# A change to a kernel

A Trainium2 kernel in raw Bass. Each change is traced through the code before it is run; then its result is given, and at the end why.

## The inputs

From the reference program:

~~~python
kernel_name = 'mk_adaln_d1_jaxref_r8_dee7d3'
~~~

The reference program's inputs, by name, type and shape:

~~~text
L0_attn_hidden_states: float32 [16, 256, 256]
L0_attn_wq_a: float32 [192, 256]
L0_attn_q_norm_w: float32 [192]
L0_attn_wq_b: float32 [3072, 192]
L0_attn_wkv_a: float32 [128, 256]
L0_attn_kv_norm_w: float32 [64]
L0_attn_wkv_b: float32 [4096, 64]
L0_attn_wo: float32 [256, 2048]
L0_ffn_router_weight: float32 [256]
L0_ffn_router_bias: float32 [1]
L0_ffn_w1: float32 [256, 1024]
L0_ffn_b1: float32 [1024]
L0_ffn_w2: float32 [1024, 256]
L0_ffn_b2: float32 [256]
L0_c: float32 [16, 256]
L0_wmod: float32 [256, 1536]
~~~

## The kernel

This version passes the check below. Parts that the changes do not touch are left out, as marked.

~~~python
from contextlib import ExitStack
import numpy as np
import concourse.bass as bass
from concourse import mybir
F32 = mybir.dt.float32
F32R = mybir.dt.float32r
ACT = mybir.ActivationFunctionType
ALU = mybir.AluOpType
P = 128
B, S, D = 16, 256, 256
NH, QL, KL, DR, DN, DV = 16, 192, 64, 64, 128, 128
DFF = 1024
NT = S // P
KD = D // P
NP = NH // 2
NG = NP // 4
WA = QL + KL + DR
KW1 = QL - P
SCORE = 3 * P
NF = DFF // P
SCALE = float(DN + DR) ** -0.5
# ... lines 22 to 29 stand in the diff
                w1, b1, w2, b2, c, wmod, ident_in, mask_in, rope_rows, rope_tokens, out):
    mod_rows = nc.dram_tensor("mod_rows", (B, 4 * D), F32, kind="Internal").ap()
    with ExitStack() as ctx:
        def sb(name, shape, dt=F32, own=ctx):
            return own.enter_context(nc.sbuf_tensor(name, shape, dt))
        def sem(name):
            return ctx.enter_context(nc.semaphore(name))
        banks = ctx.enter_context(nc.psum_tensor("bank", [P, 8, 512], F32))
        bank = [banks[:, i, :] for i in range(8)]
        x_sb = sb("x_sb", [P, B * NT * D])
        ident = sb("ident", [P, P])
        mod_t = sb("mod_t", [P, 4 * B])
# ... lines 42 to 61 left out
        qn_t0 = sb("qn_t0", [P, B * S])
        qn_t1 = sb("qn_t1", [P, B * S])
# ... lines 64 to 90 left out
        a_ctx = ExitStack()
# ... lines 92 to 97 left out
        key_t = sb("key_t", [P, B * S], F32, a_ctx)
        lat = sb("lat", [P, B * NT * KL], F32, a_ctx)
        late = B // 2 * S
# ... lines 101 to 134 stand in the diff
        scored = sb("scored", [P, 2, 2, SCORE], F32, a_ctx)
        row_min = sb("row_min", [P, 2, 4], F32, a_ctx)
# ... lines 137 to 143 stand in the diff
        a_ctx.close()
        w1_nat = qn_t0[:, 0:KD * DFF]
# ... lines 146 to 157 left out
        ld_small = sem("ld_small")
        ld_first = sem("ld_first")
# ... lines 160 to 165 left out
        ld_rope = sem("ld_rope")
        ld_x = [sem(f"ld_x{n}") for n in range(len(GROUPS))]
        mod_stored = sem("mod_stored")
# ... lines 169 to 174 left out
        s_wa_t = sem("s_wa_t")
        s_wa_sb = sem("s_wa_sb")
        s_modt = sem("s_modt")
        mod_t_done = sem("mod_t_done")
        s_mod = sem("s_mod")
        s_mod_sb = sem("s_mod_sb")
        mod_out_done = sem("mod_out_done")
        s_wo_t = sem("s_wo_t")
        s_wo_sb = sem("s_wo_sb")
        s_wout = sem("s_wout")
        s_wout_hi = sem("s_wout_hi")
        s_wout_free = sem("s_wout_free")
        s_wq = sem("s_wq")
        s_wq_hi = sem("s_wq_hi")
        s_wq_lo = sem("s_wq_lo")
# ... lines 190 to 198 left out
        p_norm = sem("p_norm")
        p_tq = sem("p_tq")
        p_tk = sem("p_tk")
        p_kq = sem("p_kq")
        p_kk = sem("p_kk")
# ... lines 204 to 219 left out
        a_pv = sem("a_pv")
        a_ohi = sem("a_ohi")
        a_olo = sem("a_olo")
        a_out = sem("a_out")
        a_gated = sem("a_gated")
        gated_free = sem("gated_free")
# ... lines 226 to 252 left out
        def leave(eng, own):
            eng.sem_inc(left[own], 1)
        def enter(eng, own, n):
            for e, s in left.items():
                if e != own:
                    eng.wait_ge(s, n)
# ... lines 259 to 261 left out
            return w[:, 2 * g * D:2 * g * D + 2 * D]
# ... lines 263 to 277 stand in the diff
            mod_in = wmod.rearrange("(k p) n -> p k n", p=P)
# ... lines 279 to 300 stand in the diff
            sp.dma_start(b2_row[:, :], b2.rearrange("(a n) -> a n", a=1).broadcast_to([P, D])).then_inc(ld_ffn_small, 16)
            sp.dma_start(rw_row[:, :], router_w.rearrange("(a n) -> a n", a=1).broadcast_to([P, D])).then_inc(ld_ffn_small, 16)
            sp.dma_start(rb_col[:, 0:1], router_b.rearrange("(a n) -> a n", a=1).broadcast_to([P, 1])).then_inc(ld_ffn_small, 16)
            sp.wait_ge(s_wq, NP)
            sp.dma_start(wmod_late, mod_in[:, :, 2 * D:6 * D]).then_inc(ld_mod_late, 16)
# ... lines 306 to 317 stand in the diff
            sp.dma_start(gate_a[:, :], mod_rows[0:1, 0:D].broadcast_to([P, D])).then_inc(gate_loaded, 16)
            with sp.Fori(1, B) as b:
                sp.wait_ge(a_gated, b)
                sp.dma_start(gate_a[:, :], mod_rows[bass.ds(b, 1), 0:D].broadcast_to([P, D])).then_inc(gate_loaded, 16)
            leave(sp, "sync")
            sp.wait_ge(q_split, 2 * B)
            sp.dma_start(w1_nat.rearrange("p (k n) -> p k n", k=KD), w1.rearrange("(k p) n -> p k n", p=P)).then_inc(ld_ffn[0], 16)
            sp.dma_start(w2_nat.rearrange("p (k n) -> p k n", k=NF), w2.rearrange("(k p) n -> p k n", p=P)).then_inc(ld_ffn[1], 16)
            def next_h(b, slot):
                sp.wait_ge(f_h2, b + 1)
                load_h(b + 2, slot)
            def next_g(b, slot):
                sp.wait_ge(f_gated, b + 1)
                load_g(b + 2, slot)
            def store(b, slot):
                sp.wait_ge(f_done, b + 1)
# ... lines 334 to 346 left out
            for slot in range(2):
                sp.wait_ge(stored[slot], 16 * (B // 2))
        @block.tensor
        def _(pe):
# ... lines 351 to 356 left out
            def later(b, n):
                return not isinstance(b, int) or b >= n
            pe.wait_ge(ld_ident, 16)
            pe.wait_ge(ld_c, 16)
# ... lines 361 to 372 stand in the diff
                for k in range(KD):
# ... lines 374 to 379 stand in the diff
                    pe.wait_ge(exp_c, 1)
# ... lines 381 to 388 left out
            def project_x(n, t):
                pe.wait_ge(p_hsb, n + 1)
                if n < 2:
                    pe.wait_ge(s_wa_sb, KD)
                else:
                    pe.wait_ge(p_rows, n - 1)
                for k in range(KD):
                    c0 = k * S + t * P
                    last = mm(bank[2 + 2 * (n % 2) + t][:, 0:WA], h_t[:, n % 2, c0:c0 + P], wa_t[:, k * WA:k * WA + WA],
                              start=(k == 0), stop=(k == KD - 1))
# ... lines 399 to 428 stand in the diff
                    h, t = 2 * n + j // 2, j % 2
                    last = nc.tensor.transpose(to[:, j * P:j * P + P], wo_nat[t][:, h * P:h * P + P], ident[:, :])
                last.then_inc(s_wo_t, 1)
            def head_queries(n, to):
                pe.wait_ge(ld_heads, 16 * 9)
                pe.wait_ge(kv_scaled, n + 1)
                if n == 0:
                    pe.wait_ge(mod_t_done, 1)
# ... lines 437 to 443 left out
                nc.tensor.transpose(to[0:KW1, 3 * P:4 * P], wqp_nat[:, n, P:QL], ident[:, :]).then_inc(s_wq, 1)
            def head_outputs(n, to):
# ... lines 446 to 449 left out
                last.then_inc(s_wout, 1)
            def absorb(b, place):
                n, kind, to = absorbed(b, place)
                if kind == 0:
                    turn_wo(n, to)
                if kind == 1:
                    head_queries(n, to)
                if kind == 2:
                    head_outputs(n, to)
            def modulation(n):
                pe.wait_ge(ld_mod_late, 16)
                if n == 0:
                    pe.wait_ge(s_wout_free, NP)
                else:
                    pe.wait_ge(s_mod_sb, n)
                for k in range(KD):
# ... lines 466 to 494 stand in the diff
                if later(b, 1) or p >= 1:
# ... lines 496 to 530 left out
            def weigh(b, g):
                n2 = NG * b + g
                if g == 0:
# ... lines 534 to 539 stand in the diff
                    for k, (c0, n) in enumerate(((0, S), (S, P))):
                        for j in range(2):
                            last = mm(bank[5 + i // 2][64 * j:64 * j + 64, (i % 2) * S + S - n:(i % 2) * S + S], lat_now[:, k * KL:k * KL + KL],
                                      pt[:, i, j, c0:c0 + n], start=(i % 2 == 0 and k == 0), stop=(k == NT - 1), skip_group_check=True)
                last.then_inc(a_pv, 1)
# ... lines 545 to 552 stand in the diff
                        last = three(bank[7][:, t * D:t * D + D], (o_hi[:, i * S + t * P:i * S + t * P + P], o_lo[:, i * S + t * P:i * S + t * P + P]),
                                     (wout_hi[:, w], wout_lo[:, w]), g == 0 and half == 0 and i == 0 and t == 0,
# ... lines 555 to 593 left out
            def up_first(g):
# ... lines 595 to 602 stand in the diff
            attention(B - 1, last=True)
# ... lines 604 to 643 left out
        def _(dve):
            v = nc.vector
            step = [0]
            carried = [0]
            def link(ins):
                step[0] += 1
                ins.then_inc(vec_step, 1)
                dve.wait_ge(vec_step, step[0])
# ... lines 652 to 654 left out
            dve.wait_ge(exp_c, 1)
# ... lines 656 to 666 stand in the diff
                v.tensor_tensor(tok_gap[:, c], even[:, :, 1], odd[:, :, 1], ALU.subtract)
                link(v.tensor_tensor(tok_m2[:, c], even[:, :, 2], odd[:, :, 2], ALU.add))
# ... lines 669 to 673 left out
            def shift(i):
                c = slice(*GROUPS[i])
                dve.wait_ge(rstd_done, i + 1)
                link(v.scalar_tensor_tensor(out=tok_shift[:, c], in0=tok_mean[:, c], scalar=-0.5, in1=tok_rstd[:, c],
                                            op0=ALU.mult, op1=ALU.mult))
            def normed(n):
                if n >= 2:
                    dve.wait_ge(p_ht, n - 1)
                for t in range(NT):
                    g = n * NT + t
                    last = v.tensor_scalar(xhat[:, n % 2, t * D:t * D + D], x_sb[:, g * D:g * D + D],
                                           tok_rstd[:, g:g + 1], tok_shift[:, g:g + 1], ALU.mult, ALU.add)
                last.then_inc(p_xhat, 1)
            def rows(n):
                s = n % 2
                dve.wait_ge(p_rms, n + 1)
                if n == 0:
                    dve.wait_ge(ld_small, 48)
                if n >= 2:
                    dve.wait_ge(p_tk, n - 1)
                src = banks[:, 2 + 2 * s:4 + 2 * s, :]
# ... lines 695 to 699 left out
                v.tensor_tensor(keys[:, s, :, 0:KL], src[:, :, QL:QL + KL], r[:, :, 1:2].broadcast_to([P, NT, KL]), ALU.mult)
                v.tensor_tensor(kr_cos[:, s, :, :], src[:, :, r0:r2], rope_tok[:, :, 0:DR], ALU.mult)
# ... lines 702 to 707 stand in the diff
                    dve.wait_ge(s_wq_hi, n + 1)
                    w = slice(n * 256, n * 256 + 256)
                    v.scalar_tensor_tensor(out=wq_lo0[:, w], in0=src[:, 0:256], scalar=qw[:, 0:1], in1=wq_hi0[:, w].bitcast(F32),
                                           op0=ALU.mult, op1=ALU.subtract)
                    v.scalar_tensor_tensor(out=wq_hl1[KW1:P, w], in0=src[0:KW1, 256:512], scalar=qw[0:KW1, 1:2],
                                           in1=wq_hl1[0:KW1, w].bitcast(F32), op0=ALU.mult, op1=ALU.subtract).then_inc(s_wq_lo, 1)
                if kind == 2:
                    dve.wait_ge(s_wout_hi, n + 1)
                    w = slice(n * D, n * D + D)
                    v.tensor_tensor(wout_lo[:, w], src[:, 0:D], wout_hi[:, w].bitcast(F32), ALU.subtract).then_inc(s_wout_free, 1)
# ... lines 718 to 724 stand in the diff
                    v.tensor_scalar(gate_sign[:, 0, n * D:n * D + D], g, 0.0, 2.0, ALU.is_ge, ALU.mult)
# ... lines 726 to 766 stand in the diff
                                     (q_lo1[0:KW1, :], qn_t1[0:KW1, bass.ds(b * S, S)], q_hi1[0:KW1, :]))[part]
                v.tensor_tensor(to, full, rounded.bitcast(F32), ALU.subtract).then_inc(q_split, 1)
# ... lines 769 to 780 left out
            def rotate(b, p):
                u = NP * b + p
                dve.wait_ge(a_qgen, u + 1)
                if not isinstance(b, int) or u >= 2:
                    dve.wait_ge(a_query, u - 1)
                src = bank[0][:, S:2 * S]
                v.tensor_tensor(pe_cos[:, p % 2, :], src, rope[:, 0:S], ALU.mult)
                v.stream_shuffle(pe_rot[:, p % 2, :], src, SWAP16).then_inc(a_rot, 1)
# ... lines 789 to 815 left out
            def attention(b, first=False, last=False):
                for p in range(NP):
# ... lines 818 to 841 left out
                        gate(b - 1, 0)
# ... lines 843 to 849 stand in the diff
            def variance(b):
                if isinstance(b, int) and b == B - 1:
                    dve.wait_ge(gated_free, B + 1)
# ... lines 853 to 880 left out
            def split_h(b):
                dve.wait_ge(f_hhi, b + 1)
                v.tensor_tensor(h2_lo[:, :], bank[0 if isinstance(b, int) and b == 0 else 6][:, :], h2_hi[:, :].bitcast(F32), ALU.subtract).then_inc(f_hsplit, 1)
            def split_act(b, g):
                dve.wait_ge(f_act, (NF // 2) * b + g + 1)
# ... lines 886 to 895 stand in the diff
            attention(B - 1, last=True)
# ... lines 897 to 948 left out
            dve.wait_ge(f_w, NF)
# ... lines 950 to 956 stand in the diff
            dve.wait_ge(f_rout, 1)
# ... lines 958 to 968 left out
        def _(act):
            a = nc.scalar.activation
            act.dma_start(c_nat[:, :], c).then_inc(ld_c, 16)
            act.dma_start(rope_tok[:, :, :], rope_tokens.rearrange("(t p) n -> p t n", p=P)).then_inc(ld_small, 16)
            act.dma_start(qw[:, 0:1], q_norm_w[0:P].rearrange("(p a) -> p a", a=1)).then_inc(ld_small, 16)
            act.dma_start(qw[0:KW1, 1:2], q_norm_w[P:QL].rearrange("(p a) -> p a", a=1)).then_inc(ld_small, 16)
            act.wait_ge(s_c_t, 1)
            a(exp_t[:, :], bank[0][:, 0:KD * B], ACT.Exp, scale=-1.0).then_inc(exp_c, 1)
            for k in range(KD):
                act.wait_ge(s_wa_t, k + 1)
                a(wa_t[:, k * WA:k * WA + WA], bank[1 + k][:, 0:WA], ACT.Copy).then_inc(s_wa_sb, 1)
            def modulated(n):
                act.wait_ge(p_ht, n + 1)
                if n == 0:
                    act.wait_ge(mod_t_done, 1)
                if n >= 2:
                    act.wait_ge(p_proj, 2 * (n - 1))
                for k in range(KD):
                    last = a(h_t[:, n % 2, k * S:k * S + S], bank[0][:, k * S:k * S + S], ACT.Identity,
                             bias=mod_t[:, k * B + n:k * B + n + 1], scale=mod_t[:, (2 + k) * B + n:(2 + k) * B + n + 1])
                last.then_inc(p_hsb, 1)
            def squares(n, t):
# ... lines 991 to 996 left out
                src = bank[2 + 2 * s + t]
                a(sq_junk[:, t, 0:QL], src[:, 0:QL], ACT.Square, scale=float(QL) ** -0.5, accum_out=sumsq[:, s, 2 * t:2 * t + 1])
                a(sq_junk[:, t, QL:QL + KL], src[:, QL:QL + KL], ACT.Square, scale=float(KL) ** -0.5,
                  accum_out=sumsq[:, s, 2 * t + 1:2 * t + 2]).then_inc(p_sq, 1)
            def keep_q(n):
# ... lines 1002 to 1017 stand in the diff
                    act.wait_ge(s_wo_t, n + 1)
                    if n >= 2:
                        act.wait_ge(s_wout, n - 1)
                    a(wo_t[:, n % 2, :], src[:, :], ACT.Copy).then_inc(s_wo_sb, 1)
                if kind == 1:
                    act.wait_ge(s_wq, n + 1)
                    w = slice(n * 256, n * 256 + 256)
                    a(wq_hi0[:, w], src[:, 0:256], ACT.Copy, scale=qw[:, 0:1])
                    a(wq_hl1[0:KW1, w], src[0:KW1, 256:512], ACT.Copy, scale=qw[0:KW1, 1:2]).then_inc(s_wq_hi, 1)
# ... lines 1027 to 1056 stand in the diff
                    last = a(q_hi0[:, :], qn_t0[:, src], ACT.Copy)
                else:
                    a(q_hi1[0:KW1, :], qn_t1[0:KW1, src], ACT.Copy)
                    last = a(q_hi1[KW1:P, :], qn_t1[0:KW1, src], ACT.Copy)
                last.then_inc(q_hi_done, 1)
# ... lines 1062 to 1067 stand in the diff
                u = NP * b + p
                act.wait_ge(a_rot, u + 1)
                if not isinstance(b, int) or u >= 2:
                    act.wait_ge(a_score, 2 * (u - 1))
                src = bank[0]
                a(query[0:64, p % 2, 0:S], src[0:64, 0:S], ACT.Copy)
                a(query[64:128, p % 2, S:2 * S], src[64:128, 0:S], ACT.Copy).then_inc(a_latq, 1)
# ... lines 1075 to 1085 left out
            def keep_pt(b, p):
# ... lines 1087 to 1090 left out
                a(pt[:, p % 4, 1, :], bank[4][:, 0:SCORE], ACT.Copy).then_inc(a_pt[1], 1)
# ... lines 1092 to 1103 stand in the diff
            def group(b, p, lag):
# ... lines 1105 to 1129 left out
            def round_h(b, first=False):
# ... lines 1131 to 1133 left out
                a(h2_hi[:, :], bank[0 if first else 6][:, :], ACT.Copy).then_inc(f_hhi, 1)
            def high_w(n):
                g = n % (NF // 2)
                if n < NF // 2:
# ... lines 1138 to 1149 stand in the diff
            attention(B - 1, last=True)
# ... lines 1151 to 1172 left out
            def router(b, slot):
                act.wait_ge(f_rout, b + 1)
                if not isinstance(b, int) or b >= 2:
                    act.wait_ge(f_mixed, b - 1)
# ... lines 1177 to 1183 stand in the diff
                for slot in range(2):
# ... lines 1185 to 1189 left out
        def _(pool):
            g = nc.gpsimd
            step = [0]
            def link(ins):
                step[0] += 1
                ins.then_inc(pool_step, 1)
                pool.wait_ge(pool_step, step[0])
            pool.dma_start(kw_row[:, :], kv_norm_w.rearrange("(a n) -> a n", a=1).broadcast_to([P, KL])).then_inc(ld_kwr, 16)
            g.memset(half_neg[:, :], -0.5)
            link(g.memset(rms_eps[:, :], RMS_EPS))
            def token_rstd(i):
                c = slice(*GROUPS[i])
                pool.wait_ge(var_done, i + 1)
                g.tensor_tensor(tok_rstd[:, c], tok_var[:, c], half_neg[:, c], ALU.pow).then_inc(rstd_done, 1)
            def scale_kv(n):
                if n == 0:
                    pool.wait_ge(ld_kwr, 16)
                    pool.wait_ge(ld_kv, 16)
                part = wkv_nat[:, 4 * n:4 * n + 4, :]
                g.tensor_tensor(part, part, kw_row[:, :].rearrange("p (a c) -> p a c", a=1).broadcast_to([P, 4, KL]),
                                ALU.mult).then_inc(kv_scaled, 1)
            def rms(n):
                s = n % 2
                pool.wait_ge(p_sq, 2 * n + 2)
                link(g.tensor_tensor(rms_var[:, s, :], sumsq[:, s, :], rms_eps[:, :], ALU.add))
                if n >= 2:
                    pool.wait_ge(p_rows, n - 1)
                g.tensor_tensor(rms_r[:, s, :], rms_var[:, s, :], half_neg[:, 0:2 * NT], ALU.pow).then_inc(p_rms, 1)
            def finish_keys(n):
                s = n % 2
                pool.wait_ge(p_rows, n + 1)
                g.tensor_copy(lat[:, n * NT * KL:n * NT * KL + NT * KL].rearrange("p (t c) -> p t c", t=NT), keys[:, s, :, 0:KL])
                for t in range(NT):
                    def runs(a):
                        return a.rearrange("p (h g j) -> p h g j", h=2, g=2)
# ... lines 1225 to 1248 stand in the diff
                g.tensor_tensor(pe_rot[:, p % 2, :], pe_rot[:, p % 2, :], rope[:, S:2 * S], ALU.mult).then_inc(pool_step, 1)
                pool.wait_ge(pool_step, 2 * u + base_u + 1)
                pool.wait_ge(a_latq, u + 1)
                g.tensor_tensor(query[0:64, p % 2, S:2 * S], pe_rot[0:64, p % 2, :], pe_cos[0:64, p % 2, :], ALU.add).then_inc(pool_step, 1)
                pool.wait_ge(pool_step, 2 * u + base_u + 2)
                g.tensor_tensor(query[64:128, p % 2, 0:S], pe_rot[64:128, p % 2, :], pe_cos[64:128, p % 2, :], ALU.add).then_inc(a_query, 1)
                pool.wait_ge(a_query, u + 1)
            def normalise(b, p):
# ... lines 1257 to 1259 left out
                for t, (c0, n) in enumerate(((0, P), (P, S))):
                    part = probs[:, p % 2, :, c0:c0 + n]
# ... lines 1262 to 1280 left out
            def add_out(b):
                pool.wait_ge(a_gated, b + 1)
                rows = x_sb[:, bass.ds(b * NT * D, NT * D)]
                g.tensor_tensor(rows, rows, gated[:, :], ALU.add).then_inc(gated_free, 1)
                pool.wait_ge(gated_free, b + 2)
            def attention(b, first=False, last=False):
                for p in range(NP):
# ... lines 1288 to 1299 left out
                    if last and p == 4:
# ... lines 1301 to 1307 stand in the diff
            attention(B - 1, last=True)
# ... lines 1309 to 1332 left out
            scale_rows(1, 1, 1)
# ... lines 1334 to 1340 stand in the diff
            two_steps(B // 2 - 2)
# ... lines 1342 to 1346 left out
def shape_constants():
# ... lines 1348 to 1353 left out
    rows = np.stack([np.concatenate([cos[:, d], sin[:, d] if half else -sin[:, d]]) for half, d in row])
# ... lines 1355 to 1371 left out
~~~

## The check

Each version is built for the chip and then run in the instruction-level simulator with its race detector on. The run must end, and the outputs must be finite and agree with the reference within bounds. A version can fail by a data race, a semaphore race, a deadlock, NaN or inf, wrong values, a read of memory that it has not written, or a refusal by the build. The simulator fills memory that was never written with NaN and refuses most reads of bytes that still belong to an earlier tile.

## Change 1, to the kernel above

~~~diff
--- before.py
+++ after.py
@@ -22,8 +22,8 @@
 LN_EPS, RMS_EPS = 1e-5, 1e-6
 MASKED = -3.0e38
 SWAP16 = [(i + 16) % 32 for i in range(32)]
-GROUPS = [(0, 4), (4, 8), (8, 16), (16, 24), (24, 32)]
-FIRST, EACH = 3, 4
+GROUPS = [(0, 2), (2, 4), (4, 8), (8, 16), (16, 24), (24, 32)]
+FIRST, EACH = 4, 4
 DONE = FIRST + 3 * NP // EACH
 RUNS = [(half, g) for g in range(2) for half in range(2)]
 def adaln_layer(nc, x, wq_a, q_norm_w, wq_b, wkv_a, kv_norm_w, wkv_b, wo, router_w, router_b,
@@ -101,34 +101,37 @@
         wo_nat = (qn_t0[:, late:], qn_t1[:, late:])
         wkv_nat = key_t[:, late:].rearrange("p (h c) -> p h c", c=KL)
         wmod_late = wqn_nat[:, :, :].rearrange("p h r -> p (h r)")[:, 0:KD * 4 * D].rearrange("p (k n) -> p k n", k=KD)
-        s_ctx = ExitStack()
-        wa_t = sb("wa_t", [P, KD * WA], F32, s_ctx)
-        wqa_nat = sb("wqa_nat", [P, 2, D], F32, s_ctx)
-        wkva_nat = sb("wkva_nat", [P, D], F32, s_ctx)
-        wmod_nat = sb("wmod_nat", [P, KD, 2 * D], F32, s_ctx)
-        qw = sb("qw", [P, 2], F32, s_ctx)
-        kw_row = sb("kw_row", [P, KL], F32, s_ctx)
-        wo_t = sb("wo_t", [P, 2, 2 * D], F32, s_ctx)
-        mod_nat = sb("mod_nat", [B, 4 * D], F32, s_ctx)
-        gate_sign = sb("gate_sign", [B, 2, 2 * D], F32, s_ctx)
-        gate_abs = sb("gate_abs", [B, 2 * D], F32, s_ctx)
-        mod_out = sb("mod_out", [B, 4 * D], F32, s_ctx)
-        xhat = sb("xhat", [P, 2, NT * D], F32, s_ctx)
-        h_t = sb("h_t", [P, 2, KD * S], F32, s_ctx)
-        sq_junk = sb("sq_junk", [P, NT, QL + KL], F32, s_ctx)
-        sumsq = sb("sumsq", [P, 2, 2 * NT], F32, s_ctx)
-        rms_var = sb("rms_var", [P, 2, 2 * NT], F32, s_ctx)
-        rms_r = sb("rms_r", [P, 2, 2 * NT], F32, s_ctx)
-        qn = sb("qn", [P, 2, NT * QL], F32, s_ctx)
-        keys = sb("keys", [P, 2, NT, P], F32, s_ctx)
-        kr_cos = sb("kr_cos", [P, 2, NT, DR], F32, s_ctx)
-        kr_sin = sb("kr_sin", [P, 2, NT, DR], F32, s_ctx)
-        s_ctx.close()
         q_hi0 = sb("q_hi0", [P, S], F32R, a_ctx)
         q_lo0 = sb("q_lo0", [P, S], F32R, a_ctx)
         q_hi1 = sb("q_hi1", [P, S], F32R, a_ctx)
         q_lo1 = sb("q_lo1", [P, S], F32R, a_ctx)
         key_sw = sb("key_sw", [P, 2 * S], F32, a_ctx)
+        s_ctx = ExitStack()
+        qn = sb("qn", [P, 2, NT * QL], F32, s_ctx)
+        keys = sb("keys", [P, 2, NT, P], F32, s_ctx)
+        kr_cos = sb("kr_cos", [P, 2, NT, DR], F32, s_ctx)
+        kr_sin = sb("kr_sin", [P, 2, NT, DR], F32, s_ctx)
+        sq_junk = sb("sq_junk", [P, NT, QL + KL], F32, s_ctx)
+        sumsq = sb("sumsq", [P, 2, 2 * NT], F32, s_ctx)
+        rms_var = sb("rms_var", [P, 2, 2 * NT], F32, s_ctx)
+        rms_r = sb("rms_r", [P, 2, 2 * NT], F32, s_ctx)
+        wa_t = sb("wa_t", [P, KD * WA], F32, s_ctx)
+        qw = sb("qw", [P, 2], F32, s_ctx)
+        kw_row = sb("kw_row", [P, KL], F32, s_ctx)
+        wo_t = sb("wo_t", [P, 2, 2 * D], F32, s_ctx)
+        xhat = sb("xhat", [P, 2, NT * D], F32, s_ctx)
+        h_t = sb("h_t", [P, 2, KD * S], F32, s_ctx)
+        e_ctx = ExitStack()
+        wqa_nat = sb("wqa_nat", [P, 2, D], F32, e_ctx)
+        wkva_nat = sb("wkva_nat", [P, D], F32, e_ctx)
+        wmod_nat = sb("wmod_nat", [P, KD, 2 * D], F32, e_ctx)
+        e_ctx.close()
+        mod_nat = sb("mod_nat", [B, 4 * D], F32, s_ctx)
+        gate_sign = sb("gate_sign", [B, 2, 2 * D], F32, s_ctx)
+        gate_abs = sb("gate_abs", [B, 2 * D], F32, s_ctx)
+        mod_out = sb("mod_out", [B, 4 * D], F32, s_ctx)
+        s_ctx.close()
+        pt = sb("pt", [P, 4, 2, SCORE], F32, a_ctx)
         query = sb("query", [P, 2, 2 * S], F32, a_ctx)
         pe_cos = sb("pe_cos", [P, 2, S], F32, a_ctx)
         pe_rot = sb("pe_rot", [P, 2, S], F32, a_ctx)
@@ -137,7 +140,6 @@
         probs = sb("probs", [P, 2, 2, SCORE], F32, a_ctx)
         row_sum = sb("row_sum", [P, 2, 4], F32, a_ctx)
         row_inv = sb("row_inv", [P, 2, 4], F32, a_ctx)
-        pt = sb("pt", [P, 4, 2, SCORE], F32, a_ctx)
         lat_now = sb("lat_now", [P, NT * KL], F32, a_ctx)
         o_hi = sb("o_hi", [P, 2 * S], F32R, a_ctx)
         o_lo = sb("o_lo", [P, 2 * S], F32R, a_ctx)
@@ -263,15 +265,14 @@
         def absorbed(b, place):
             k = (b - FIRST) * EACH + place
             return (k // 3, k % 3, bank[6 + k % 2]) if FIRST <= b < DONE else (0, None, None)
+        def key_bank(n):
+            return bank[1 if FIRST <= n + 1 < DONE else 6]
         def last_batches(b, n):
             return isinstance(b, int) and b + n >= B
         block = ctx.enter_context(nc.Block())
         @block.sync
         def _(sp):
             sp.dma_start(ident[:, :], ident_in).then_inc(ld_ident, 16)
-            sp.dma_start(wqa_nat[:, 0, :], wq_a[0:P, :]).then_inc(ld_first, 16)
-            sp.dma_start(wqa_nat[0:KW1, 1, :], wq_a[P:QL, :]).then_inc(ld_first, 16)
-            sp.dma_start(wkva_nat[:, :], wkv_a).then_inc(ld_first, 16)
             x_rows = x.rearrange("b (t p) d -> p (b t) d", p=P)
             out_rows = out.rearrange("b (t p) d -> p (b t) d", p=P)
             x_tiles = x_sb[:, :].rearrange("p (n d) -> p n d", d=D)
@@ -279,22 +280,25 @@
             def load_x(i):
                 n0, n1 = GROUPS[i]
                 sp.dma_start(x_tiles[:, n0:n1, :], x_rows[:, n0:n1, :]).then_inc(ld_x[i], 16)
+            load_x(0)
             sp.dma_start(wmod_nat[:, :, :], mod_in[:, :, 0:2 * D]).then_inc(ld_mod, 16)
-            load_x(0)
-            load_x(1)
+            sp.dma_start(wqa_nat[:, 0, :], wq_a[0:P, :]).then_inc(ld_first, 16)
+            sp.dma_start(wqa_nat[0:KW1, 1, :], wq_a[P:QL, :]).then_inc(ld_first, 16)
+            sp.dma_start(wkva_nat[:, :], wkv_a).then_inc(ld_first, 16)
+            for i in range(1, 4):
+                load_x(i)
             heads = wq_b.rearrange("(h d) r -> d h r", d=DN + DR)
             for t in range(NT):
                 sp.dma_start(wo_nat[t], wo[t * P:t * P + P, :]).then_inc(ld_wo, 16)
             sp.dma_start(wkv_nat, wkv_b.rearrange("(h d) c -> d h c", d=P)).then_inc(ld_kv, 16)
-            load_x(2)
             sp.dma_start(wqn_nat[:, :, :], heads[0:DN, :, :]).then_inc(ld_heads, 16)
             by_pair = wq_b.rearrange("(g t d) r -> d t g r", t=2, d=DN + DR)
             for place, head in enumerate((1, 0)):
                 for n, (half, g) in enumerate(RUNS):
                     row, d = place * DR + n * 16, DN + half * 32 + g * 16
                     sp.dma_start(wqp_nat[row:row + 16, :, :], by_pair[d:d + 16, head, :, :]).then_inc(ld_heads, 16)
-            load_x(3)
             load_x(4)
+            load_x(5)
             sp.dma_start(mask_pad[:, :], mask_in).then_inc(ld_rope, 16)
             sp.dma_start(rope[:, :], rope_rows).then_inc(ld_rope, 16)
             sp.dma_start(b1_col[:, :], b1).then_inc(ld_ffn_small, 16)
@@ -306,12 +310,10 @@
             sp.wait_ge(mod_out_done, 1)
             sp.dma_start(mod_rows, mod_out[:, :]).then_inc(mod_stored, 16)
             sp.wait_ge(mod_stored, 16)
-            leave(sp, "sync")
             def load_h(b, slot):
                 sp.dma_start(mod_h[:, slot, :], mod_rows[bass.ds(b, 1), D:3 * D].broadcast_to([P, 2 * D])).then_inc(ld_modh[slot], 16)
             def load_g(b, slot):
                 sp.dma_start(mod_g[:, slot, :], mod_rows[bass.ds(b, 1), 3 * D:4 * D].broadcast_to([P, D])).then_inc(ld_modg[slot], 16)
-            enter(sp, "sync", 1)
             for slot in range(2):
                 load_h(slot, slot)
                 load_g(slot, slot)
@@ -361,12 +363,6 @@
             for k in range(KD):
                 last = nc.tensor.transpose(bank[0][:, k * B:k * B + B], c_nat[:, k * P:k * P + P], ident[0:B, 0:B])
             last.then_inc(s_c_t, 1)
-            pe.wait_ge(ld_first, 48)
-            for k in range(KD):
-                cols = slice(k * P, k * P + P)
-                nc.tensor.transpose(bank[1 + k][:, 0:P], wqa_nat[:, 0, cols], ident[:, :])
-                nc.tensor.transpose(bank[1 + k][:, P:QL], wqa_nat[0:KW1, 1, cols], ident[0:KW1, 0:KW1])
-                nc.tensor.transpose(bank[1 + k][:, QL:WA], wkva_nat[:, cols], ident[:, :]).then_inc(s_wa_t, 1)
             pe.wait_ge(silu_done, 1)
             pe.wait_ge(ld_mod, 16)
             for n in range(4):
@@ -374,6 +370,12 @@
                     last = mm(bank[7][:, n * B:n * B + B], wmod_nat[:, k, n * P:n * P + P], silu_t[:, k * B:k * B + B],
                               start=(k == 0), stop=(k == KD - 1))
             last.then_inc(s_modt, 1)
+            pe.wait_ge(ld_first, 48)
+            for k in range(KD):
+                cols = slice(k * P, k * P + P)
+                nc.tensor.transpose(bank[1 + k][:, 0:P], wqa_nat[:, 0, cols], ident[:, :])
+                nc.tensor.transpose(bank[1 + k][:, P:QL], wqa_nat[0:KW1, 1, cols], ident[0:KW1, 0:KW1])
+                nc.tensor.transpose(bank[1 + k][:, QL:WA], wkva_nat[:, cols], ident[:, :]).then_inc(s_wa_t, 1)
             def turn_x(n):
                 pe.wait_ge(p_xhat, n + 1)
                 if n == 0:
@@ -399,30 +401,34 @@
                 last.then_inc(p_proj, 1)
             def turn_q(n):
                 pe.wait_ge(p_rows, n + 1)
+                to = bank[7 if n >= B - 3 else 1]
                 if n == 0:
                     pe.wait_ge(s_wa_sb, KD)
-                elif n <= DONE - 1:
-                    pe.wait_ge(p_kk, n)
+                elif n == B - 3:
+                    pe.wait_ge(s_mod_sb, 2)
                 else:
                     pe.wait_ge(p_kq, n)
+                    if FIRST <= n < DONE:
+                        pe.wait_ge(p_kk, n)
                 for t in range(NT):
-                    nc.tensor.transpose(bank[1][:, t * P:t * P + P], qn[:, n % 2, t * P:t * P + P], ident[:, :])
-                nc.tensor.transpose(bank[1][:, S:S + P], qn[:, n % 2, S:NT * QL], ident[:, :]).then_inc(p_tq, 1)
+                    nc.tensor.transpose(to[:, t * P:t * P + P], qn[:, n % 2, t * P:t * P + P], ident[:, :])
+                nc.tensor.transpose(to[:, S:S + P], qn[:, n % 2, S:NT * QL], ident[:, :]).then_inc(p_tq, 1)
             def turn_k(n):
                 pe.wait_ge(p_norm, n + 1)
-                if n < DONE - 1:
+                if FIRST <= n + 1 < DONE:
                     pe.wait_ge(p_kq, n + 1)
                 else:
-                    pe.wait_ge(s_wq_lo, NP)
-                    pe.wait_ge(p_kk, n)
-                to = bank[1 if n < DONE - 1 else 6]
+                    if n >= 1:
+                        pe.wait_ge(p_kk, n)
+                    if n + 1 == DONE:
+                        pe.wait_ge(s_wq_lo, NP)
                 for t in range(NT):
-                    last = nc.tensor.transpose(to[:, t * P:t * P + P], keys[:, n % 2, t, :], ident[:, :])
+                    last = nc.tensor.transpose(key_bank(n)[:, t * P:t * P + P], keys[:, n % 2, t, :], ident[:, :])
                 last.then_inc(p_tk, 1)
             def turn_wo(n, to):
                 pe.wait_ge(ld_wo, 32)
                 if n == 0:
-                    pe.wait_ge(mod_t_done, 1)
+                    pe.wait_ge(p_kk, FIRST - 1)
                 else:
                     pe.wait_ge(s_wq_lo, n)
                 for j in range(4):
@@ -466,29 +472,6 @@
                     last = mm(bank[7][0:B, :], silu_t[:, k * B:k * B + B], wmod_late[:, k, n * 512:n * 512 + 512],
                               start=(k == 0), stop=(k == KD - 1))
                 last.then_inc(s_mod, 1)
-            turn_x(0)
-            project_x(0, 0)
-            turn_x(1)
-            project_x(0, 1)
-            for b in range(B + 1):
-                if b + 1 < B:
-                    project_x(b + 1, 0)
-                absorb(b, 0)
-                if b + 2 < B:
-                    turn_x(b + 2)
-                absorb(b, 1)
-                if b + 1 < B:
-                    project_x(b + 1, 1)
-                absorb(b, 2)
-                if b >= 1:
-                    turn_q(b - 1)
-                absorb(b, 3)
-                if b >= 1:
-                    turn_k(b - 1)
-                if b in (DONE + 2, DONE + 4):
-                    modulation((b - DONE - 2) // 2)
-            leave(pe, "tensor")
-            enter(pe, "tensor", 1)
             def queries(b, p):
                 if p == 0:
                     pe.wait_ge(q_hi_done, 2 * (b + 1))
@@ -534,6 +517,8 @@
                     pe.wait_ge(lat_ready, b + 1)
                 if later(b, 1) or g >= 1:
                     pe.wait_ge(a_olo, 2 * n2)
+                else:
+                    pe.wait_ge(p_kk, B)
                 for i in range(4):
                     for j in range(2):
                         pe.wait_ge(a_pt[j], 4 * n2 + i + 1)
@@ -545,8 +530,11 @@
             def project(b, g, half, pairs):
                 n2 = NG * b + g
                 pe.wait_ge(a_olo, 2 * n2 + half + 1)
-                if g == 0 and half == 0 and later(b, 1):
-                    pe.wait_ge(a_gated, b)
+                if g == 0 and half == 0:
+                    if later(b, 1):
+                        pe.wait_ge(a_gated, b)
+                    else:
+                        pe.wait_ge(p_kq, B)
                 for i in pairs:
                     w = slice((4 * g + 2 * half + i) * D, (4 * g + 2 * half + i) * D + D)
                     for t in range(NT):
@@ -595,8 +583,31 @@
                 pe.wait_ge(f_hsplit, 1)
                 pe.wait_ge(f_w, g + 1)
                 up_part(0, g)
-            queries(0, 0)
-            queries(0, 1)
+            turn_x(0)
+            project_x(0, 0)
+            turn_x(1)
+            project_x(0, 1)
+            for b in range(B + 1):
+                if b + 1 < B:
+                    project_x(b + 1, 0)
+                absorb(b, 0)
+                if b + 2 < B:
+                    turn_x(b + 2)
+                absorb(b, 1)
+                if b == B - 2:
+                    queries(0, 0)
+                if b + 1 < B:
+                    project_x(b + 1, 1)
+                absorb(b, 2)
+                if b >= 1:
+                    turn_q(b - 1)
+                absorb(b, 3)
+                if b >= 1:
+                    turn_k(b - 1)
+                if b in (DONE + 1, DONE + 2):
+                    modulation(b - DONE - 1)
+                if b == B - 1:
+                    queries(0, 1)
             attention(0, first=True)
             with pe.Fori(1, B - 1) as b:
                 attention(b)
@@ -656,11 +667,16 @@
             link(v.tensor_scalar_add(one_t[:, :], exp_t[:, :], 1.0))
             link(v.reciprocal(sig_t[:, :], one_t[:, :]))
             v.tensor_tensor(silu_t[:, :], bank[0][:, 0:KD * B], sig_t[:, :], ALU.mult).then_inc(silu_done, 1)
-            def statistics(i):
+            def statistics(i, part=0, parts=1):
                 dve.wait_ge(ld_x[i], 16)
-                for n in range(*GROUPS[i]):
+                n0, n1 = GROUPS[i]
+                size = (n1 - n0) // parts
+                for n in range(n0 + part * size, n0 + part * size + size):
                     last = v.bn_stats(bn_raw[:, n, :], x_sb[:, n * D:n * D + D])
-                link(last)
+                if part == parts - 1:
+                    link(last)
+                    moments(i)
+            def moments(i):
                 c = slice(*GROUPS[i])
                 even, odd = bn_raw[:, c, 0:3], bn_raw[:, c, 3:6]
                 v.tensor_tensor(tok_mean[:, c], even[:, :, 1], odd[:, :, 1], ALU.add)
@@ -702,6 +718,12 @@
                 v.tensor_tensor(kr_sin[:, s, :, 0:DR // 2], src[:, :, r1:r2], rope_tok[:, :, DR:DR + DR // 2], ALU.mult)
                 v.tensor_tensor(kr_sin[:, s, :, DR // 2:DR], src[:, :, r0:r1], rope_tok[:, :, DR + DR // 2:2 * DR],
                                 ALU.mult).then_inc(p_rows, 1)
+            def keep_k(n):
+                dve.wait_ge(p_tk, n + 1)
+                if n == B // 2:
+                    dve.wait_ge(s_wout, NP)
+                    dve.wait_ge(s_wq, NP)
+                v.tensor_copy(key_t[:, n * S:n * S + S], key_bank(n)[:, 0:S]).then_inc(p_kk, 1)
             def absorb(b, place):
                 n, kind, src = absorbed(b, place)
                 if kind == 1:
@@ -718,7 +740,7 @@
             def modulation(n):
                 dve.wait_ge(s_mod, n + 1)
                 v.tensor_copy(mod_nat[:, n * 512:n * 512 + 512], bank[7][0:B, :]).then_inc(s_mod_sb, 1)
-            def gates():
+            def gate_sizes():
                 dve.wait_ge(s_mod_sb, 2)
                 for n, part in enumerate((0, 3)):
                     g = mod_nat[:, part * D:part * D + D]
@@ -726,41 +748,13 @@
                     last = v.scalar_tensor_tensor(out=gate_sign[:, 1, n * D:n * D + D], in0=g, scalar=-1.0, in1=g,
                                                   op0=ALU.mult, op1=ALU.max)
                 link(last)
+            def gates():
                 link(v.tensor_scalar_max(gate_abs[:, :], gate_sign[:, 1, :], 0.25))
                 for n, part in enumerate((0, 3)):
                     v.scalar_tensor_tensor(out=mod_out[:, part * D:part * D + D], in0=gate_sign[:, 0, n * D:n * D + D],
                                            scalar=-1.0, in1=gate_abs[:, n * D:n * D + D], op0=ALU.add, op1=ALU.mult)
                 v.tensor_scalar_add(mod_out[:, D:2 * D], mod_nat[:, 2 * D:3 * D], 1.0)
                 v.tensor_copy(mod_out[:, 2 * D:3 * D], mod_nat[:, D:2 * D]).then_inc(mod_out_done, 1)
-            statistics(0)
-            dve.wait_ge(s_modt, 1)
-            v.tensor_copy(mod_t[:, 0:2 * B], bank[7][:, 0:2 * B])
-            v.tensor_scalar_add(mod_t[:, 2 * B:4 * B], bank[7][:, 2 * B:4 * B], 1.0).then_inc(mod_t_done, 1)
-            shift(0)
-            normed(0)
-            normed(1)
-            statistics(1)
-            shift(1)
-            normed(2)
-            for b in range(B):
-                rows(b)
-                absorb(b, 0)
-                absorb(b, 1)
-                if b in (1, 5, 9):
-                    shift(2 + b // 4)
-                if b + 3 < B:
-                    normed(b + 3)
-                absorb(b, 2)
-                absorb(b, 3)
-                if b in (0, 3, 7):
-                    statistics(2 + (b + 1) // 4)
-                if b in (DONE + 2, DONE + 4):
-                    modulation((b - DONE - 2) // 2)
-                if b == DONE + 4:
-                    gates()
-            leave(dve, "vector")
-            enter(dve, "vector", 1)
-            dve.wait_ge(ld_rope, 32)
             def split_q(b, part):
                 dve.wait_ge(q_hi_done, 2 * b + part + 1)
                 to, full, rounded = ((q_lo0[:, :], qn_t0[:, bass.ds(b * S, S)], q_hi0[:, :]),
@@ -843,7 +837,6 @@
                     if p == 5 and not last:
                         split_q(b + 1, 0)
                         split_q(b + 1, 1)
-            base = step[0]
             def chain(b, n, ins):
                 ins.then_inc(vec_step, 1)
                 dve.wait_ge(vec_step, 2 * b + base + n)
@@ -886,10 +879,51 @@
                 a = slice(g * 512, g * 512 + 512)
                 v.tensor_tensor(act_lo[:, a], act_full[:, a], act_hi[:, a].bitcast(F32), ALU.subtract).then_inc(f_lo, 1)
             v.memset(q_lo1[KW1:P, :].bitcast(F32), 0.0)
-            for part in range(2):
-                split_q(0, part)
-            rotate(0, 0)
+            statistics(0)
+            dve.wait_ge(s_modt, 1)
+            v.tensor_copy(mod_t[:, 0:2 * B], bank[7][:, 0:2 * B])
+            v.tensor_scalar_add(mod_t[:, 2 * B:4 * B], bank[7][:, 2 * B:4 * B], 1.0).then_inc(mod_t_done, 1)
+            shift(0)
+            normed(0)
+            statistics(1)
+            shift(1)
+            normed(1)
+            statistics(2)
+            shift(2)
+            normed(2)
+            for b in range(B):
+                if b == B - 1:
+                    dve.wait_ge(ld_rope, 32)
+                    rotate(0, 0)
+                rows(b)
+                if b >= 2:
+                    keep_k(b - 2)
+                absorb(b, 0)
+                absorb(b, 1)
+                if b in (1, 5, 9):
+                    shift(3 + b // 4)
+                if b + 3 < B:
+                    normed(b + 3)
+                absorb(b, 2)
+                absorb(b, 3)
+                if b == 0:
+                    statistics(3)
+                if b in (2, 3):
+                    statistics(4, b - 2, 2)
+                if b in (6, 7):
+                    statistics(5, b - 6, 2)
+                    split_q(0, b - 6)
+                if b in (DONE + 2, DONE + 3):
+                    modulation(b - DONE - 2)
+                if b == DONE + 3:
+                    gate_sizes()
+                if b == DONE + 4:
+                    gates()
+            keep_k(B - 2)
             rotate(0, 1)
+            keep_k(B - 1)
+            dve.wait_ge(mod_out_done, 1)
+            base = step[0]
             attention(0, first=True)
             with dve.Fori(1, B - 1) as b:
                 attention(b)
@@ -950,7 +984,7 @@
             products(0)
             for t in range(NT):
                 gate(B - 1, t)
-            enter(dve, "vector", 2)
+            enter(dve, "vector", 1)
             dve.wait_ge(ld_ffn_small, 16 * 4)
             v.tensor_scalar(rb_col[:, 1:2], rb_col[:, 0:1], 0.5, None, ALU.mult)
             score(0, 0)
@@ -1002,16 +1036,11 @@
                 act.wait_ge(p_tq, n + 1)
                 if n == B // 2:
                     act.wait_ge(s_wo_t, NP)
-                a(qn_t0[:, n * S:n * S + S], bank[1][:, 0:S], ACT.Copy)
+                src = bank[7 if n >= B - 3 else 1]
+                a(qn_t0[:, n * S:n * S + S], src[:, 0:S], ACT.Copy)
                 for t in range(NT):
-                    last = a(qn_t1[0:KW1, n * S + t * P:n * S + t * P + P], bank[1][t * KW1:t * KW1 + KW1, S:S + P], ACT.Copy)
+                    last = a(qn_t1[0:KW1, n * S + t * P:n * S + t * P + P], src[t * KW1:t * KW1 + KW1, S:S + P], ACT.Copy)
                 last.then_inc(p_kq, 1)
-            def keep_k(n):
-                act.wait_ge(p_tk, n + 1)
-                if n == B // 2:
-                    act.wait_ge(s_wout, NP)
-                    act.wait_ge(s_wq, NP)
-                a(key_t[:, n * S:n * S + S], bank[1 if n < DONE - 1 else 6][:, 0:S], ACT.Copy).then_inc(p_kk, 1)
             def absorb(b, place):
                 n, kind, src = absorbed(b, place)
                 if kind == 0:
@@ -1027,30 +1056,10 @@
                 if kind == 2:
                     act.wait_ge(s_wout, n + 1)
                     a(wout_hi[:, n * D:n * D + D], src[:, 0:D], ACT.Copy).then_inc(s_wout_hi, 1)
-            modulated(0)
-            squares(0, 0)
-            modulated(1)
-            squares(0, 1)
-            act.wait_ge(ld_small, 48)
-            for b in range(B + 1):
-                if b + 1 < B:
-                    squares(b + 1, 0)
-                absorb(b, 0)
-                if b + 2 < B:
-                    modulated(b + 2)
-                absorb(b, 1)
-                if b + 1 < B:
-                    squares(b + 1, 1)
-                absorb(b, 2)
-                if b >= 1:
-                    keep_q(b - 1)
-                absorb(b, 3)
-                if b >= 1:
-                    keep_k(b - 1)
-            leave(act, "scalar")
-            enter(act, "scalar", 1)
             def round_q(b, part):
                 src = bass.ds(b * S, S)
+                if isinstance(b, int) and b == 0:
+                    act.wait_ge(p_kq, 1)
                 if part == 0:
                     if not isinstance(b, int) or b >= 1:
                         act.wait_ge(a_qgen, NP * b)
@@ -1062,6 +1071,8 @@
             def swap_key(b, half):
                 if half == 0 and (not isinstance(b, int) or b >= 2):
                     act.wait_ge(a_score, 2 * NP * (b - 1))
+                if isinstance(b, int) and b == 0:
+                    act.wait_ge(p_kk, 1)
                 own, other = slice(half * 64, half * 64 + 64), slice(64 - half * 64, P - half * 64)
                 a(key_sw[own, bass.ds((b % 2) * S, S)], key_t[other, bass.ds(b * S, S)], ACT.Copy).then_inc(k_swapped, 1)
             def latent_rows(b, p):
@@ -1092,12 +1103,16 @@
             def keep_latent(b):
                 if not isinstance(b, int) or b >= 1:
                     act.wait_ge(a_pv, NG * b)
+                else:
+                    act.wait_ge(p_norm, 1)
                 a(lat_now[:, :], lat[:, bass.ds(b * NT * KL, NT * KL)], ACT.Copy).then_inc(lat_ready, 1)
             def round_o(b, g, half):
                 n2 = NG * b + g
                 act.wait_ge(a_pv, n2 + 1)
                 if not isinstance(b, int) or n2 >= 1 or half:
                     act.wait_ge(a_out, 2 * n2 + half)
+                else:
+                    act.wait_ge(mod_stored, 16)
                 a(o_hi[:, :], bank[5 + half][:, :], ACT.Copy).then_inc(a_ohi, 1)
             def before(b, p, lag):
                 return (b, p - lag) if p >= lag else (b - 1, p - lag + NP)
@@ -1138,12 +1153,31 @@
                     a(w1_part(w1_hi[:, :], g), w1_part(w1_nat, g), ACT.Copy).then_inc(f_hi_w, 1)
                 else:
                     a(w2_part(w2_hi[:, :], g), w2_part(w2_nat, g), ACT.Copy).then_inc(f_hi_w, 1)
+            modulated(0)
+            squares(0, 0)
+            modulated(1)
+            squares(0, 1)
+            act.wait_ge(ld_small, 48)
+            for b in range(B + 1):
+                if b + 1 < B:
+                    squares(b + 1, 0)
+                absorb(b, 0)
+                if b + 2 < B:
+                    modulated(b + 2)
+                absorb(b, 1)
+                if b + 1 < B:
+                    squares(b + 1, 1)
+                absorb(b, 2)
+                if b == B - 1:
+                    latent_rows(0, 0)
+                if b >= 1:
+                    keep_q(b - 1)
+                absorb(b, 3)
+                if b in (5, 6):
+                    round_q(0, b - 5)
+                if b in (7, 8):
+                    swap_key(0, b - 7)
             keep_latent(0)
-            for part in range(2):
-                round_q(0, part)
-            for half in range(2):
-                swap_key(0, half)
-            latent_rows(0, 0)
             attention(0, first=True)
             with act.Fori(1, B - 1) as b:
                 attention(b)
@@ -1177,7 +1211,7 @@
                 a(rout_t[:, slot, :], rout[:, slot, :], ACT.Tanh, bias=rb_col[:, 1:2], scale=0.5).then_inc(f_tanh, 1)
             gelus(0, True)
             round_h(1)
-            enter(act, "scalar", 2)
+            enter(act, "scalar", 1)
             router(0, 0)
             router(1, 1)
             with act.Fori(0, (B - 2) // 2) as i:
@@ -1225,24 +1259,7 @@
                     dst = keys[:, s, t, KL:P].rearrange("p (g h j) -> p h g j", g=2, h=2)
                     last = g.tensor_tensor(dst, runs(kr_cos[:, s, t, :]), runs(kr_sin[:, s, t, :]), ALU.add)
                 last.then_inc(p_norm, 1)
-            token_rstd(0)
-            token_rstd(1)
-            rms(0)
-            for b in range(B):
-                finish_keys(b)
-                if b + 1 < B:
-                    rms(b + 1)
-                if b in (0, 3, 7):
-                    token_rstd(2 + (b + 1) // 4)
-                if FIRST - 2 <= b < FIRST - 2 + NP // 2:
-                    for n in range(2):
-                        scale_kv(2 * (b - FIRST + 2) + n)
-            pool.wait_ge(p_norm, B)
-            leave(pool, "gpsimd")
-            enter(pool, "gpsimd", 1)
-            pool.wait_ge(ld_rope, 32)
-            pool.sem_inc(gated_free, 1)
-            base_u = step[0]
+            base_u = B + 1
             def finish_rope(b, p):
                 u = NP * b + p
                 pool.wait_ge(a_rot, u + 1)
@@ -1301,7 +1318,23 @@
                         shift_rows(0, 0)
                     if last and p == 6:
                         rstd(1)
-            finish_rope(0, 0)
+            pool.sem_inc(gated_free, 1)
+            token_rstd(0)
+            token_rstd(1)
+            token_rstd(2)
+            rms(0)
+            for b in range(B):
+                finish_keys(b)
+                if b + 1 < B:
+                    rms(b + 1)
+                if b == B - 2:
+                    pool.wait_ge(ld_rope, 32)
+                    finish_rope(0, 0)
+                if b in (0, 3, 7):
+                    token_rstd(3 + (b + 1) // 4)
+                if FIRST - 2 <= b < FIRST - 2 + NP // 2:
+                    for n in range(2):
+                        scale_kv(2 * (b - FIRST + 2) + n)
             attention(0, first=True)
             with pool.Fori(1, B - 1) as b:
                 attention(b)
@@ -1334,7 +1367,7 @@
             shift_rows(1, 1)
             ahead(2, 0, 2)
             add_out(B - 1)
-            enter(pool, "gpsimd", 2)
+            enter(pool, "gpsimd", 1)
             two_steps(0)
             with pool.Fori(1, B // 2 - 2) as i:
                 two_steps(i)
~~~

### Trace

1. Hunks in order.
 - `GROUPS` has six entries. `FIRST` 3→4, so `DONE` = 4+24//4 = 10.
 - SBUF: `q_hi0..q_lo1` and `key_sw` leave the s_ctx overlay. s_ctx is reordered, `e_ctx` is nested in it, and `pt` moves to the front of the later tiles.
 - `key_bank(n)`: bank 1 for n = 3..8, otherwise 6.
 - SP: DMA order; `leave`/`enter` dropped.
 - PE: `wa` transposes after the modulation matmuls; `turn_q` on bank 7 for n ≥ 13; new waits in `turn_k`, `turn_wo`, `weigh`, `project`; prologue loop moved, with `queries(0,0)` and `queries(0,1)` inside.
 - DVE: `statistics` split, `keep_k` taken over from ACT, `gate_sizes` split off, `rotate`/`split_q` inside the loop, `base` later.
 - ACT: `round_q`, `swap_key`, `latent_rows` inside the loop; new waits on `p_kq`, `p_kk`, `p_norm`, `mod_stored`.
 - Pool: `base_u = B + 1`, `finish_rope(0, 0)` at b=14, barrier gone.
 - Final `enter(..., 2)` becomes 1.

2. Groups. `normed(0)` uses tokens 0,1, `normed(1)` 2,3, `normed(2)` 4,5, covered by shift 0, 1, 2. `normed(4)` (token 8) runs at b=1 after `shift(3)`, `normed(8)` at b=5 after `shift(4)`, `normed(12)` at b=9 after `shift(5)`. Statistics 3, 4, 5 end at b = 0, 3, 7, and Pool takes `token_rstd` 3, 4, 5 at b = 0, 3, 7. Each split covers 4+4 tokens, and only the last part links and calls `moments`. Consistent.

3. Bank 6. `turn_k(0..2)` write it. The first absorb (k=0, b=4) waits `p_kk` ≥ 3, which is `keep_k(2)`. Absorbs use 6/7 during b=4..9, while `turn_k(3..8)` use bank 1. `turn_k(9)` returns to 6 after `p_kk` 9 and `s_wq_lo` 8 (k=22 is the last on bank 6). Later ones wait `p_kk` n. `weigh` first waits `p_kk` 16. Closed.

4. Bank 1. `turn_k(3)` waits `p_kq` 4; `turn_q(4)` waits `p_kk` 4; up to `turn_q(9)` waiting `p_kk` 9. `turn_q(10..12)` wait `p_kq` n. Before attention, `turn_q(15)` has waited `p_kq` 15, so `keep_q(12)` is finished before any score could reuse bank 1.

5. Bank 7. k=23 is freed by `s_wout_free` 8 before `modulation(0)` at b=11; `modulation(1)` at b=12 waits `s_mod_sb` 1. `turn_q(13)` waits `s_mod_sb` 2, then 14 and 15 wait `p_kq`. `project` waits `p_kq` 16. `keep_q` picks bank 7 by the same test. Closed.

6. Bank 0. `queries(0,0)` at b=14 follows `project_x(15, 0)`, which waits `p_hsb` ≥ 16: `modulated(15)` has read the bank. No `turn_x` follows b=13. The output of `queries` as read by `rotate` and `latent_rows` is bank 0; most of its body is left out.

7. Could the b=14..16 weave deadlock? Pool b=14: `finish_keys(14)`, `rms(15)`, then `finish_rope(0,0)` waits `a_rot` 1 and `a_latq` 1.
 - DVE gives `a_rot` at b=15 ahead of `rows(15)`, needing only `a_qgen` 1 from PE b=14 and `ld_rope`.
 - ACT gives `a_latq` at b=15, after `keep_q(13)`, which needs `turn_q(13)` (`p_rows` 14, `s_mod_sb` 2 from DVE b=13).
 - `queries(0,0)` needs `q_hi_done` 2 (ACT b=5,6); `split_q` is at DVE b=6,7.
 - `rows(15)` needs `rms(15)`, issued before Pool stops, and `p_tk` 14, from `turn_k(13)`, which needs `p_norm` 14 and `keep_k(12)` at DVE b=14.
 - `turn_k(14)` needs `p_norm` 15 and `keep_k(13)`, after `rows(15)`. `queries(0,1)` then runs; `keep_k(14)` precedes `rotate(0,1)`; `turn_k(15)` needs `p_kk` 15; `keep_k(15)` is last.
 
 No cycle.

8. Earlier trips. DVE b=4 is `rows(4)`, `keep_k(2)`, absorbs; PE b=4 waits `p_kk` 3 in `turn_wo(0)`, and `rows(4)` needs only `project_x(4,1)` from PE b=3. At b=9/10 `keep_k(8)` waits `s_wout` 8 and `s_wq` 8, both from PE b=9 before `turn_k(8)`. `keep_q(8)` waits `s_wo_t` 8, given by k=21 (b=9, place 1), ahead of it. `scale_kv` runs at Pool b=2..5; `head_queries(0)` is at b=4. No cycle.

9. Overlay offsets in bytes, small tiles taken as 32-byte padded: qn 0, keys 3072, kr_cos 5120, kr_sin 6144, sq_junk 7168, statistics to 9312, wa_t to 11872, qw, kw_row to 12160, wo_t to 16256, xhat to 20352, h_t to 24448, mod_nat to 28544, gate_sign to 32640, gate_abs to 34688, mod_out to 38784. Later tiles: pt 0–12288, query to 16384, pe_cos to 18432, pe_rot to 20480, scored to 26624, row_min, probs to 32800, sums, lat_now to 33376, o_hi to 35424, o_lo to 37472. The s_ctx peak falls by moving wqa/wkva/wmod under mod_nat, so space is no concern.

10. Does an early write hit live bytes?
 - `latent_rows(0,0)` writes query slot 0 (12288–14336), inside wo_t only, whose last PE read is b=9; `a_rot` carries that order.
 - `rotate(0,0)` writes pe_cos[0]/pe_rot[0] over xhat; `turn_x(15)` at PE b=13 precedes `a_qgen`.
 - `rotate(0,1)` touches the start of h_t[0], read last by `project_x(14)`. PE completes matmuls in order, as the Trainium skill's TensorE page states.
 - pt covers qn, keys, kr, sq_junk, wa_t; it needs attention transposes, after `turn_k(15)`, which waits `p_norm` 16 and follows `p_rows` 16.

11. `keep_latent(0)` writes lat_now over gate_abs, waiting only `p_norm` 1. Is the DVE read of gate_abs ordered? ACT has passed `keep_q(15)`: `p_tq` 16, from `turn_q(15)` after `p_rows` 16, and `rows(15)` is after `gates()` (b=14) on a FIFO engine. Ordered.

12. scored and probs over mod_nat and gate_sign: DVE executes `dve.wait_ge(mod_out_done, 1)` before attention. o_hi over mod_out, which a DMA reads: `round_o` waits `act.wait_ge(mod_stored, 16)`, the full DMA count. o_lo follows `a_ohi`. e_ctx tiles under mod_nat: PE reads ended long before `s_mod`.

13. `key_t` now has DVE as writer and ACT/PE as readers. `swap_key(0)` waits `p_kk` 1. `swap_key(1)` has no direct wait, but `keep_q(15)` reaches ACT after `rows(15)`, later than `keep_k(12)`. Batches 13..15 follow `weigh`'s `p_kk` 16 and `a_pv`, on which ACT waits. PE itself passes `p_kk` 15. Reading PSUM fp32 on VectorE is legal.

14. Counts. Pool links: 1 memset + 16 `rms` = 17 = `B + 1`, all issued before `finish_rope` at b=14. `base` is taken after all DVE links, and `chain` reads it only when called. All five printed first `leave` calls vanish and the printed second enters drop to 1. PE's final part and the remaining `leave` calls are left out, as are the placements of `mod_h`, `mod_g` and `gate_a`, which SP now fills right after `mod_stored`; that wait already follows all modulation reads.

15. Weighing: no fault is met in the printed lines. The riskiest new access is o_hi over mod_out, closed by `act.wait_ge(mod_stored, 16)`; next is lat_now over gate_abs, closed through `p_rows` 16 and `p_tq` 16. What remains is the unseen body of `queries` and the SP target buffers. The forecast is a pass.

Verdict before the run: it passes the check (chance of passing: 77 in 100).

### Result

The version passed the check. It also gave the right result on a Trainium2 chip.

## Why change 1 passed

A near version failed with a data race:

~~~text
RaceCondition: Single-core race (core 0)
WRITE(o_hi) without proper synchronization with prior op READ(mod_out) that updates mod_stored to 16, but this WRITE only waited on mod_stored >= 0. The prior op is SDMA packets on HWDGE queue of SP (qSPDynamicHW) engines 0,1,2,3,4,5,6,7,8,9,10,11,12,13,14,15 (#29 on engine 0).
Prior Instruction I-84 :  SP DMACopy wait:S[mod_out_done]>=1 out=[dt.float32@mod_rows_set:[[1024, 16], [1, 1024]]] in=[dt.float32@mod_out_set:[[1024, 16], [1, 1024]]] queue=qSPDynamicHW mode=Copy oob_is_err=True cce_op=AluOpType.bypass single_packet=False ant_dge_precooked=True  update:S[mod_stored]+=16
[cut]
~~~

From that version to this one:

~~~diff
--- before.py
+++ after.py
@@ -1112,4 +1112,6 @@
                 if not isinstance(b, int) or n2 >= 1 or half:
                     act.wait_ge(a_out, 2 * n2 + half)
+                else:
+                    act.wait_ge(mod_stored, 16)
                 a(o_hi[:, :], bank[5 + half][:, :], ACT.Copy).then_inc(a_ohi, 1)
             def before(b, p, lag):
~~~

The change deletes the barrier that separated the prologue from attention: on SP, `leave(sp, "sync")` after `sp.wait_ge(mod_stored, 16)`, and on ACT, `enter(act, "scalar", 1)`. `o_hi` reuses bytes released with `s_ctx`. With 32-byte padding of small tiles, `mod_out` spans 34688 to 38784 and `o_hi` 33376 to 35424, so 736 bytes per partition are shared. SP's DMA `sp.dma_start(mod_rows, mod_out[:, :])` reads them, and the first `round_o` writes them.

The deciding rule comes from the message: an engine that overwrites a DMA's source must itself be ordered after that DMA's completion, here by its count on `mod_stored`. The DMA skill page adds that only the full 16 means all engines have finished.

In the near version the first `round_o` skipped `a_out` and waited on nothing from SP. The message names exactly this pair: WRITE(o_hi) against READ(mod_out), "only waited on mod_stored >= 0". The lines `else:` / `act.wait_ge(mod_stored, 16)` are the whole difference, and this version passed. The earlier kernel had the barrier instead. This version also gave the right result on a chip; the near version on a chip is not run.

The trace in hindsight. The forecast was right. Step 12 decided it, naming `o_hi` over `mod_out` and `act.wait_ge(mod_stored, 16)`; step 9's offsets support it when recounted.

Step 8 is false in "`rows(4)` needs only `project_x(4,1)` from PE b=3": it also waits `p_tk` 3, given by `turn_k(2)` at PE b=3. That needs `p_kk` 2, from `keep_k(1)` at DVE b=3, so there is still no cycle.

Step 14 is false in "the remaining `leave` calls are left out": SP's remaining `leave(sp, "sync")` is printed, after the loop that loads `gate_a`. The verdict does not rest on it.

Left-out lines carry step 6 (body of `queries`), step 10's "attention transposes", step 12's "`o_lo` follows `a_ohi`", and step 14 (`mod_h`, `mod_g`, `gate_a` placement). The pass settles these doubts for the simulator's check.

To carry over. When a change removes a barrier between phases whose tiles share bytes, check that the first writer of each reused tile waits for the old tile's last reader, a DMA's full completion count included.
